# A change to a kernel

A Trainium2 kernel in raw Bass. Each change is traced through the code before it is run; then its result is given, and at the end why.

## The inputs

From the reference program:

~~~python
kernel_name = 'mk_adj_preln_d1_adj_r2_506873'
_drawn_inputs = setup_inputs
def setup_inputs(seed: int=0):
    np.random.seed(seed)
    _w = jnp.asarray
    def _rec_inputs():
        import jax
        import jax.numpy as jnp
        _gk = jax.random.key(seed)
        x = -0.000125 + 0.9999 * jax.random.normal(jax.random.fold_in(_gk, 1), (64, 128, 512), jnp.float32)
        _w = (1.0 + jnp.arange(128, dtype=jnp.float32)) ** (-0.5)
        _w = _w / _w.mean()
        _pij = jnp.clip(0.03125 * _w[:, None] * _w[None, :], 0.0, 1.0)
        _a = jax.random.uniform(jax.random.fold_in(_gk, 2), (128, 128)) < _pij
        adj = _a.astype(jnp.int32)
        return (x, adj)
    x, adj = _rec_inputs()
    def _L0_gnn_setup():
        import jax, jax.numpy as jnp
        import numpy as np
        B, N, E, H = (64, 256, 512, 16)
        DH = E // H
        key = jax.random.key(seed)
        ks = jax.random.split(key, 5)
        x = jax.random.normal(ks[0], (B, N, E), dtype=jnp.float32)
        Wqkv = jax.random.normal(ks[1], (E, 3 * E), dtype=jnp.float32) * 0.02
        bqkv = jnp.zeros((3 * E,), dtype=jnp.float32)
        Wproj = jax.random.normal(ks[2], (E, E), dtype=jnp.float32) * 0.02
        bproj = jnp.zeros((E,), dtype=jnp.float32)
        adj = jax.random.randint(ks[3], (N, N), 0, 2, dtype=jnp.int32)
        return {'x': x, 'Wqkv': Wqkv, 'bqkv': bqkv, 'Wproj': Wproj, 'bproj': bproj, 'adj': adj}
    _L0_gnn_all = _L0_gnn_setup()
    _L0_gnn_in = {k: v for k, v in _L0_gnn_all.items() if k in ('Wqkv', 'bqkv', 'Wproj', 'bproj')}
    del _L0_gnn_all
    return {'x': x, 'adj': adj, 'L0_gnn_Wqkv': _L0_gnn_in['Wqkv'], 'L0_gnn_bqkv': _L0_gnn_in['bqkv'], 'L0_gnn_Wproj': _L0_gnn_in['Wproj'], 'L0_gnn_bproj': _L0_gnn_in['bproj']}
def setup_inputs(seed=0):
    import zlib
    import numpy as np
    out = dict(_drawn_inputs(seed))
    spreads = {'L0_gnn_bqkv': (0.0, 0.1), 'L0_gnn_bproj': (0.0, 0.1)}
    factors = {}
    for name, (base, spread) in spreads.items():
        noise = np.random.default_rng([zlib.crc32(name.encode()), seed]).standard_normal(out[name].shape)
        drawn = base * np.exp(spread * noise) if base else spread * noise
        out[name] = jnp.asarray(drawn.astype(out[name].dtype))
    for name, factor in factors.items():
        out[name] = (out[name] * factor).astype(out[name].dtype)
    return out
~~~

## The kernel

This version passes the check below. Parts that the changes do not touch are left out, as marked.

~~~python
from contextlib import ExitStack
import concourse.bass as bass
from concourse import mybir
F32 = mybir.dt.float32
F32R = mybir.dt.float32r
I32 = mybir.dt.int32
ALU = mybir.AluOpType
ACT = mybir.ActivationFunctionType
AX_X = mybir.AxisListType.X
P = 128
HEADS = 16
EPS = 1e-5
MASKED = 2.0 ** 126
GROUP = 4
QUADRANT = 32
UNROLL = 2
def wait(engine, semaphore, value):
    if isinstance(value, int) and value <= 0:
        return
    engine.wait_ge(semaphore, value)
def graph_attention_block(nc, x, adj, w_qkv, b_qk_columns, b_v_columns, w_proj, b_proj, out):
    BATCHES, N, E = x.shape
    GROUPS = BATCHES // GROUP
    CHUNKS = E // P
    HPC = HEADS // CHUNKS
    DH = E // HEADS
    SCALE = float(DH) ** -0.5
    assert N == P and DH == QUADRANT and CHUNKS == GROUP and GROUPS % UNROLL == 0
    with ExitStack() as ctx:
        def sb(name, shape, dt=F32):
            return ctx.enter_context(nc.sbuf_tensor(name, shape, dt))
        def bank(name):
            return ctx.enter_context(nc.psum_tensor(name, [P, 512], F32))
        def sem(name):
            return ctx.enter_context(nc.semaphore(name))
# ... lines 36 to 39 left out
        bqk = sb("bqk", [P, 2 * CHUNKS])
# ... lines 41 to 45 left out
        x_in = sb("x_in", [P, 2, E])
# ... lines 47 to 52 left out
        q_pairs = sb("q_pairs", [P, 2, CHUNKS, 2, GROUP * N], F32R)
        kt = sb("kt", [P, 2, CHUNKS, GROUP * N])
        v = sb("v", [P, 2 * GROUP, E])
        kdiag_hi = sb("kdiag_hi", [P, CHUNKS, 2, 2, N], F32R)
        kdiag_lo = sb("kdiag_lo", [P, CHUNKS, 2, 2, N], F32R)
# ... lines 58 to 61 left out
        pt = sb("pt", [P, CHUNKS, HPC * N])
        yt_hi = sb("yt_hi", [P, CHUNKS, N], F32R)
        yt_lo = sb("yt_lo", [P, CHUNKS, N], F32R)
        residual = sb("residual", [P, 2, E])
        ps_scores = [bank("ps_scores0"), bank("ps_scores1")]
        ps_pt = [bank("ps_pt0"), bank("ps_pt1")]
        ps_qk = bank("ps_qk")
        ps_vo = bank("ps_vo")
        ps_ht = bank("ps_ht")
        ps_yt = bank("ps_yt")
        def q_bank(attention):
            return ps_qk if attention else ps_scores[0]
        def ht_bank(i, t):
            return (ps_ht, ps_yt, ps_vo, ps_pt[0])[t] if isinstance(i, int) and i == 0 else ps_ht
# ... lines 76 to 81 left out
        zeroed = sem("zeroed")
# ... lines 83 to 89 left out
        stats_ready = sem("stats_ready")
# ... lines 91 to 98 left out
        kt_ready = sem("kt_ready")
        q_in_psum = sem("q_in_psum")
        q_hi_ready = sem("q_hi_ready")
        q_ready = sem("q_ready")
        v_in_psum = sem("v_in_psum")
        v_ready = sem("v_ready")
        kdiag_hi_ready = sem("kdiag_hi_ready")
        kdiag_shifted_ready = sem("kdiag_shifted_ready")
        kdiag_ready = sem("kdiag_ready")
        scores_in_psum = sem("scores_in_psum")
        scores_masked = sem("scores_masked")
# ... lines 110 to 114 left out
        pt_ready = sem("pt_ready")
        pv_done = sem("pv_done")
        yt_hi_ready = sem("yt_hi_ready")
        yt_ready = sem("yt_ready")
        proj_in_psum = sem("proj_in_psum")
        res_biased = sem("res_biased")
        out_ready = sem("out_ready")
        def part(w, n):
            return w[:, :, n * E:(n + 1) * E]
# ... lines 124 to 129 left out
        W_K, W_Q, W_V, W_PROJ = range(4)
        pieces = [(W_K, slice(0, P)), (W_Q, slice(0, P)), (W_V, slice(0, E)),
                  (W_K, slice(P, E)), (W_Q, slice(P, E)), (W_PROJ, slice(0, E))]
        K_FIRST, Q_FIRST, V_ALL, K_REST, Q_REST, PROJ_ALL = range(6)
        adj_int = pt[:, 0, 0:P].bitcast(I32)
        def x_arrival(i, t):
            slot = t % 2
            if isinstance(i, int) and i == 0:
                return (x_in[:, slot, :], x_loaded[slot], 16) if t < 2 else (residual[:, slot, :], early_x_loaded[slot], 16)
            return x_in[:, slot, :], x_loaded[slot], 16 * (2 * i + t // 2)
        HALF = P // 2
        def half(jj):
            return slice(HALF * jj, HALF * (jj + 1))
        def spread(j, shifted):
            quadrant = (j + 2) % 4 if shifted else j
            return slice(QUADRANT * quadrant, QUADRANT * (quadrant + 1)), j // 2, j % 2
        def by_head(tile):
            return tile.rearrange("p (h n) -> p h n", h=HPC)
        def pipeline(engine, step, attention_step):
            first, last = 3, GROUPS - 1
            turns = (last - first + 1) // UNROLL
            for i in range(first):
                for t in range(GROUP):
                    step(i, t, i % 2, i < GROUPS, 1 <= i, 2 <= i, i == 2 and t == 0)
            with engine.Fori(first, first + turns * UNROLL, UNROLL) as base:
                for u in range(UNROLL):
                    for t in range(GROUP):
                        step(base + u, t, (first + u) % 2, True, True, True, False)
            for i in range(first + turns * UNROLL, GROUPS + 1):
                for t in range(GROUP):
                    step(i, t, i % 2, i < GROUPS, True, True, False)
            for t in range(GROUP):
                attention_step(GROUPS + 1, t, (GROUPS + 1) % 2)
        def has_next(i, t):
            return not isinstance(i, int) or 0 <= 4 * (i - 2) + t + 1 < BATCHES
        def group_steps(i, t):
            return 4 * (i - 1) if t < GROUP - 1 else 4 * i
        block = ctx.enter_context(nc.Block())
        @block.sync
        def _(sp):
            def load_x(i, t):
                f = 4 * i + t
                tile, loaded, _ = x_arrival(i, t)
                if not (isinstance(i, int) and i == 0):
                    sp.wait_ge(ht_in_psum, f - 1)
                sp.dma_start(tile, x[bass.ds(f, 1)].rearrange("b n e -> (b n) e")).then_inc(loaded, 16)
            def store(b, slot):
                sp.wait_ge(out_ready, b + 1)
                sp.dma_start(out[bass.ds(b, 1)].rearrange("b n e -> (b n) e"), residual[:, slot, :]).then_inc(stored[slot], 16)
            def load_weights(n):
                source = w_proj if n == W_PROJ else w_qkv[:, (E, 0, 2 * E)[n]:(2 * E, E, 3 * E)[n]]
                sp.dma_start(weights[n][0], source.rearrange("(k p) n -> p k n", p=P)).then_inc(w_loaded[n], 16)
# ... lines 182 to 185 left out
            sp.dma_start(adj_int, adj).then_inc(consts_loaded, 16)
            sp.dma_start(bqk[:, :], b_qk_columns).then_inc(consts_loaded, 16)
            sp.dma_start(bv[:, :], b_v_columns).then_inc(consts_loaded, 16)
            sp.dma_start(out_bias[:, :], b_proj.to_broadcast([P, E])).then_inc(consts_loaded, 16)
            load_weights(W_V)
            load_weights(W_PROJ)
            def step(i, t, par, front, middle, attention, opening):
                slot = t % 2
                if front and not (isinstance(i, int) and i == 0):
                    load_x(i, t)
                if attention:
                    a = 4 * (i - 2) + t
                    earlier = isinstance(i, int) and i == 2 and t < 2
                    if not earlier:
                        store(a - 2, slot)
                        sp.wait_ge(stored[slot], 16 * (2 * (i - 2) + t // 2))
                    sp.dma_start(residual[:, slot, :], x[bass.ds(a, 1)].rearrange("b n e -> (b n) e")).then_inc(res_loaded[slot], 16)
            pipeline(sp, step, lambda i, t, par: step(i, t, par, False, False, True, False))
            for b in (BATCHES - 2, BATCHES - 1):
                store(b, b % 2)
            for slot in range(2):
                sp.wait_ge(stored[slot], 16 * (BATCHES // 2))
        @block.gpsimd
        def _(pool):
            nc.gpsimd.memset(identity[:, :], 0.0).then_inc(zeroed, 1)
            nc.gpsimd.memset(minus_half[:, :], -0.5).then_inc(zeroed, 1)
            pool.wait_ge(zeroed, 2)
            nc.gpsimd.affine_select(out=identity[:, :], in_=identity[:, :], compare_op=ALU.not_equal, fill=1.0, base=0,
                                    pattern=[[-1, P]], channel_multiplier=1).then_inc(identity_ready, 1)
            nc.gpsimd.memset(kdiag_hi[:, :, :, :, :].bitcast(F32), 0.0).then_inc(zeroed, 1)
            nc.gpsimd.memset(kdiag_lo[:, :, :, :, :].bitcast(F32), 0.0).then_inc(zeroed, 1)
            def inverse_std(f, slot):
                pool.wait_ge(eps_added, f + 1)
                nc.gpsimd.tensor_tensor(rstd[:, slot, :], var_eps[:, slot, :], minus_half[:, :], ALU.pow).then_inc(rstd_ready, 1)
            def bias_residual(i, t):
                slot = t % 2
                pool.wait_ge(res_loaded[slot], 16 * (2 * (i - 2) + t // 2 + 1))
                pool.wait_ge(out_bias_ready, 1)
                nc.gpsimd.tensor_tensor(residual[:, slot, :], residual[:, slot, :], out_bias[:, :],
                                        ALU.add).then_inc(res_biased, 1)
            def normalise_probs(a, c):
                pool.wait_ge(inv_sum_ready, 4 * a + c + 1)
                heads = slice(HPC * c, HPC * (c + 1))
                nc.gpsimd.tensor_tensor(by_head(probs[:, c, :]), by_head(probs[:, c, :]),
                                        inv_sum[:, heads].unsqueeze(2).to_broadcast([P, HPC, N]),
                                        ALU.mult).then_inc(probs_ready, 1)
            def step(i, t, par, front, middle, attention, opening):
                a = 4 * (i - 2) + t
                if attention:
                    if not opening:
                        bias_residual(i, t)
                    normalise_probs(a, 0)
                if front:
                    inverse_std(4 * i + t, t % 2)
                if attention:
                    normalise_probs(a, 1)
                    normalise_probs(a, 2)
                    normalise_probs(a, 3)
                    if opening:
                        bias_residual(i, t)
            def attention_step(i, t, par):
                a = 4 * (i - 2) + t
                for c in range(CHUNKS):
                    normalise_probs(a, c)
                bias_residual(i, t)
            pipeline(pool, step, attention_step)
        @block.scalar
        def _(act):
            def split_high(piece):
                n, columns = pieces[piece]
                act.wait_ge(w_loaded[n], 16)
                stage, high, _ = weights[n]
                nc.scalar.activation(high[:, :, columns], stage[:, :, columns], ACT.Copy).then_inc(w_hi_ready, 1)
            def exp_chunk(a, c):
                act.wait_ge(neg_max_ready, 4 * a + c + 1)
                for h in range(HPC * c, HPC * (c + 1)):
                    tile = probs[:, c, N * (h % HPC):N * (h % HPC + 1)]
                    last = nc.scalar.activation(tile, tile, ACT.Exp, bias=neg_max[:, h:h + 1], scale=-1.0, accum_out=row_sum[:, h:h + 1])
                last.then_inc(exp_ready, 1)
            def keep_v(m, i, t, par):
                act.wait_ge(v_in_psum, m + 1)
                wait(act, pv_done, 16 * (i - 2))
                nc.scalar.activation(v[:, GROUP * (1 - par) + t, :], ps_vo[:, :], ACT.Copy).then_inc(v_ready, 1)
            def pt_chunk(a, c):
                act.wait_ge(pt_in_psum, 4 * a + c + 1)
                wait(act, pv_done, 4 * a)
                nc.scalar.activation(pt[:, c, :], ps_pt[c % 2][:, :], ACT.Copy).then_inc(pt_ready, 1)
            def spread_shifted(a, i, t, par, quadrants, first):
                npar, nt = (par if t < 3 else 1 - par, (t + 1) % GROUP)
                if first:
                    wait(act, scores_in_psum, 4 * (a + 1))
                    act.wait_ge(zeroed, 4)
                    act.wait_ge(kt_ready, group_steps(i, t))
                for j in quadrants:
                    rows, jj, block = spread(j, True)
                    nc.scalar.activation(kdiag_hi[rows, :, jj, block, :],
                                         kt[QUADRANT * j:QUADRANT * (j + 1), npar, :, N * nt:N * (nt + 1)],
                                         ACT.Copy).then_inc(kdiag_shifted_ready, 1)
            def yt_high(a):
                act.wait_ge(pv_done, 4 * (a + 1))
                wait(act, proj_in_psum, a)
                nc.scalar.activation(yt_hi[:, :, :], ps_yt[:, :].rearrange("p (c n) -> p c n", c=CHUNKS),
                                     ACT.Copy).then_inc(yt_hi_ready, 1)
            def step(i, t, par, front, middle, attention, opening):
                f, m, a = 4 * i + t, 4 * (i - 1) + t, 4 * (i - 2) + t
                if attention:
                    exp_chunk(a, 0)
                if middle:
                    if isinstance(i, int) and i == 1 and t == 0:
                        act.wait_ge(consts_loaded, 64)
                    act.wait_ge(k_in_psum, m + 1)
                    wait(act, kdiag_ready, 16 * (i - 2))
                    nc.scalar.activation(kt[:, 1 - par, t, :], ps_qk[:, :], ACT.Identity,
                                         bias=bqk[:, CHUNKS + t:CHUNKS + t + 1]).then_inc(kt_ready, 1)
                if attention:
                    exp_chunk(a, 1)
                    exp_chunk(a, 2)
                    exp_chunk(a, 3)
                    pt_chunk(a, 0)
                if has_next(i, t):
                    spread_shifted(a, i, t, par, (0, 1), True)
                if attention:
                    pt_chunk(a, 1)
                if has_next(i, t):
                    spread_shifted(a, i, t, par, (2, 3), False)
                if middle:
                    act.wait_ge(q_in_psum, m + 1)
                    wait(act, scores_in_psum, 16 * (i - 2))
                    for jj in range(2):
                        nc.scalar.activation(q_pairs[half(jj), 1 - par, t, jj, :], q_bank(attention)[half(jj), :], ACT.Identity,
                                             bias=bqk[half(jj), t:t + 1]).then_inc(q_hi_ready, 1)
                if attention:
                    pt_chunk(a, 2)
                    pt_chunk(a, 3)
                if front:
                    act.wait_ge(ht_in_psum, f + 1)
                    wait(act, v_in_psum, 4 * (i - 1))
                    nc.scalar.activation(ht_hi[:, par, :, N * t:N * (t + 1)], ht_bank(i, t)[:, :].rearrange("p (k n) -> p k n", k=CHUNKS),
                                         ACT.Relu).then_inc(ht_hi_ready, 1)
                if attention:
                    yt_high(a)
                if middle:
                    keep_v(m, i, t, par)
                if isinstance(i, int):
                    for piece in {(0, 1): (K_FIRST,), (0, 2): (Q_FIRST,), (0, 3): (V_ALL, K_REST, Q_REST),
                                  (1, 0): (PROJ_ALL,)}.get((i, t), ()):
                        split_high(piece)
            def attention_step(i, t, par):
                a = 4 * (i - 2) + t
                exp_chunk(a, 0)
                if t > 0:
                    yt_high(a - 1)
                exp_chunk(a, 1)
                exp_chunk(a, 2)
                exp_chunk(a, 3)
                if has_next(i, t):
                    spread_shifted(a, i, t, par, (0, 1), True)
                pt_chunk(a, 0)
                if has_next(i, t):
                    spread_shifted(a, i, t, par, (2, 3), False)
                pt_chunk(a, 1)
                pt_chunk(a, 2)
                pt_chunk(a, 3)
            pipeline(act, step, attention_step)
            yt_high(BATCHES - 1)
        @block.vector
        def _(dve):
            def row_stats(i, t):
                tile, loaded, count = x_arrival(i, t)
                dve.wait_ge(loaded, count)
                nc.vector.bn_stats(stats[:, :], tile).then_inc(stats_ready, 1)
            def moments(f, slot):
                nc.vector.bn_aggr(mean_var[:, slot, :], stats[:, :]).then_inc(moments_ready, 1)
                dve.wait_ge(moments_ready, f + 1)
                nc.vector.tensor_scalar(var_eps[:, slot, :], mean_var[:, slot, 1:2], EPS, None, ALU.add).then_inc(eps_added, 1)
            def normalise(i, t):
                f, slot = 4 * i + t, t % 2
                dve.wait_ge(rstd_ready, f + 1)
                rows = x_arrival(i, t)[0]
                nc.vector.tensor_scalar(rows, rows, mean_var[:, slot, 0:1], rstd[:, slot, :],
                                        ALU.subtract, ALU.mult).then_inc(normed_ready, 1)
            def split_low(piece):
                n, columns = pieces[piece]
                dve.wait_ge(w_hi_ready, piece + 1)
                stage, high, low = weights[n]
                nc.vector.tensor_tensor(low[:, :, columns], stage[:, :, columns], high[:, :, columns].bitcast(F32),
                                        ALU.subtract).then_inc(w_ready, 1)
            def low_ht(i, t, par):
                f = 4 * i + t
                dve.wait_ge(ht_hi_ready, f + 1)
                nc.vector.scalar_tensor_tensor(out=ht_lo[:, par, :, N * t:N * (t + 1)],
                                               in0=ht_bank(i, t)[:, :].rearrange("p (k n) -> p k n", k=CHUNKS), scalar=0.0,
                                               in1=ht_hi[:, par, :, N * t:N * (t + 1)].bitcast(F32),
                                               op0=ALU.max, op1=ALU.subtract).then_inc(ht_ready, 1)
            def widen_bv():
                dve.wait_ge(consts_loaded, 64)
                wide = bv[:, :].unsqueeze(2).to_broadcast([P, CHUNKS, P])
                nc.vector.tensor_copy(yt_hi[:, :, :], wide).then_inc(bv_wide_ready, 1)
                dve.wait_ge(bv_wide_ready, 1)
                nc.vector.tensor_tensor(yt_lo[:, :, :], wide, yt_hi[:, :, :].bitcast(F32), ALU.subtract).then_inc(bv_wide_ready, 1)
            def make_out_bias():
                dve.wait_ge(bv_projected, 1)
                nc.vector.tensor_tensor(out_bias[:, :], ps_yt[:, :], out_bias[:, :], ALU.add).then_inc(out_bias_ready, 1)
            def make_mask():
                dve.wait_ge(consts_loaded, 64)
                dve.wait_ge(identity_ready, 1)
                nc.vector.tensor_tensor(mask_bias[:, :], adj_int, identity[:, :], ALU.add).then_inc(mask_step, 1)
                dve.wait_ge(mask_step, 1)
                nc.vector.tensor_scalar(mask_bias[:, :], mask_bias[:, :], 0.0, None, ALU.is_gt).then_inc(mask_step, 1)
                dve.wait_ge(mask_step, 2)
                nc.vector.tensor_scalar(mask_bias[:, :], mask_bias[:, :], 1.0, -MASKED, ALU.subtract, ALU.mult).then_inc(mask_step, 1)
                dve.wait_ge(mask_step, 3)
            def masked_max(a, c):
                dve.wait_ge(scores_in_psum, 4 * a + c + 1)
                wait(dve, pt_in_psum, 4 * a + c - 3)
                nc.vector.scalar_tensor_tensor(out=by_head(probs[:, c, :]), in0=by_head(ps_scores[c % 2][:, :]), scalar=-SCALE,
                                               in1=mask_bias[:, :].unsqueeze(1).to_broadcast([P, HPC, N]),
                                               op0=ALU.mult, op1=ALU.add).then_inc(scores_masked, 1)
                heads = slice(HPC * c, HPC * (c + 1))
                dve.wait_ge(scores_masked, 4 * a + c + 1)
                nc.vector.tensor_reduce(neg_max[:, heads], by_head(probs[:, c, :]), AX_X, ALU.min).then_inc(neg_max_ready, 1)
            def invert_sum(a, c):
                heads = slice(HPC * c, HPC * (c + 1))
                dve.wait_ge(exp_ready, 4 * a + c + 1)
                nc.vector.reciprocal(inv_sum[:, heads], row_sum[:, heads]).then_inc(inv_sum_ready, 1)
            def add_residual(b, slot):
                dve.wait_ge(proj_in_psum, b + 1)
                dve.wait_ge(res_biased, b + 1)
                nc.vector.tensor_tensor(residual[:, slot, :], ps_vo[:, :], residual[:, slot, :], ALU.add).then_inc(out_ready, 1)
            def spread_high(a, i, t, par):
                npar, nt = (par if t < 3 else 1 - par, (t + 1) % GROUP)
                dve.wait_ge(kt_ready, group_steps(i, t))
                wait(dve, scores_in_psum, 4 * (a + 1))
                dve.wait_ge(zeroed, 4)
                for j in range(HPC):
                    rows, jj, block = spread(j, False)
                    nc.vector.tensor_copy(kdiag_hi[rows, :, jj, block, :],
                                          kt[rows, npar, :, N * nt:N * (nt + 1)]).then_inc(kdiag_hi_ready, 1)
            def spread_low(a, t, par):
                npar, nt = (par if t < 3 else 1 - par, (t + 1) % GROUP)
                for j in range(HPC):
                    rows, jj, block = spread(j, False)
                    dve.wait_ge(kdiag_hi_ready, 4 * (a + 1) + j + 1)
                    nc.vector.tensor_tensor(kdiag_lo[rows, :, jj, block, :], kt[rows, npar, :, N * nt:N * (nt + 1)],
                                            kdiag_hi[rows, :, jj, block, :].bitcast(F32),
                                            ALU.subtract).then_inc(kdiag_ready, 1)
            def yt_low(a):
                dve.wait_ge(yt_hi_ready, a + 1)
                nc.vector.tensor_tensor(yt_lo[:, :, :], ps_yt[:, :].rearrange("p (c n) -> p c n", c=CHUNKS),
                                        yt_hi[:, :, :].bitcast(F32), ALU.subtract).then_inc(yt_ready, 1)
            def first_front():
                def rows(t):
                    row_stats(0, t)
                    dve.wait_ge(stats_ready, t + 1)
                    moments(t, t % 2)
                rows(0)
                rows(1)
                normalise(0, 0)
                rows(2)
                normalise(0, 1)
                rows(3)
                normalise(0, 2)
                low_ht(0, 0, 0)
                normalise(0, 3)
                low_ht(0, 1, 0)
                split_low(K_FIRST)
                low_ht(0, 2, 0)
                split_low(Q_FIRST)
                low_ht(0, 3, 0)
                split_low(V_ALL)
                split_low(K_REST)
                split_low(Q_REST)
            def step(i, t, par, front, middle, attention, opening):
                f, m, a = 4 * i + t, 4 * (i - 1) + t, 4 * (i - 2) + t
                if not middle:
                    if t == 0:
                        first_front()
                    return
                if attention:
                    masked_max(a, 0)
                if front:
                    row_stats(i, t)
                if attention:
                    masked_max(a, 1)
                if front:
                    dve.wait_ge(stats_ready, f + 1)
                if attention:
                    invert_sum(a, 0)
                if front:
                    moments(f, t % 2)
                if attention:
                    masked_max(a, 2)
                    invert_sum(a, 1)
                    masked_max(a, 3)
                    invert_sum(a, 2)
                if has_next(i, t):
                    spread_high(a, i, t, par)
                if attention and not opening:
                    add_residual(a - 1, (t - 1) % 2)
                if attention:
                    invert_sum(a, 3)
                if has_next(i, t):
                    spread_low(a, t, par)
                if opening:
                    make_out_bias()
                if front:
                    normalise(i, t)
                for jj in range(2):
                    dve.wait_ge(q_hi_ready, 2 * m + jj + 1)
                    done = nc.vector.scalar_tensor_tensor(out=q_pairs[half(1 - jj), 1 - par, t, jj, :],
                                                          in0=q_bank(attention)[half(jj), :], scalar=bqk[half(jj), t:t + 1],
                                                          in1=q_pairs[half(jj), 1 - par, t, jj, :].bitcast(F32),
                                                          op0=ALU.add, op1=ALU.subtract)
                done.then_inc(q_ready, 1)
                if front:
                    low_ht(i, t, par)
                if isinstance(i, int) and (i, t) == (1, 0):
                    split_low(PROJ_ALL)
                if isinstance(i, int) and (i, t) == (1, 1):
                    widen_bv()
                    make_mask()
                if attention:
                    yt_low(a)
            def attention_step(i, t, par):
                a = 4 * (i - 2) + t
                masked_max(a, 0)
                masked_max(a, 1)
                invert_sum(a, 0)
                masked_max(a, 2)
                if t > 0:
                    yt_low(a - 1)
                invert_sum(a, 1)
                masked_max(a, 3)
                invert_sum(a, 2)
                if has_next(i, t):
                    spread_high(a, i, t, par)
                invert_sum(a, 3)
                if has_next(i, t):
                    spread_low(a, t, par)
                add_residual(a - 1, (t - 1) % 2)
# ... lines 526 to 529 left out
        def _(pe):
            pe.wait_ge(identity_ready, 1)
            def three_passes(out_tile, stationary, moving, ks, first, last):
                (s_hi, s_lo), (m_hi, m_lo) = stationary, moving
                for k in ks:
                    for n, (s, m) in enumerate(((s_hi, m_hi), (s_hi, m_lo), (s_lo, m_hi))):
                        done = nc.tensor.matmul(out_tile, s(k), m(k), start=(first and k == ks[0] and n == 0),
                                                stop=(last and k == ks[-1] and n == 2))
                return done
            def projection(out_tile, stationary, moving, half):
                ks = list(range(CHUNKS // 2)) if half == 0 else list(range(CHUNKS // 2, CHUNKS))
                return three_passes(out_tile, stationary, moving, ks, half == 0, half == 1)
            def parts(hi, lo, at):
                return (lambda k: at(hi, k)), (lambda k: at(lo, k))
            def qk_half(bank, i, t, par, offset, half):
                return projection(bank[:, :],
                                  parts(wqkv_hi, wqkv_lo, lambda w, k: w[:, k, offset + P * t:offset + P * (t + 1)]),
                                  parts(ht_hi, ht_lo, lambda h, k: h[:, 1 - par, k, :]), half)
            def k_half(i, t, par, half, attention, opening):
                m = 4 * (i - 1) + t
                if half == 0:
                    if isinstance(i, int) and i == 1 and t < 2:
                        pe.wait_ge(w_ready, (K_FIRST, K_REST)[t] + 1)
                    if t == 0:
                        pe.wait_ge(ht_ready, 4 * i)
                    if attention and not opening:
                        pe.wait_ge(q_ready, m)
                    else:
                        wait(pe, kt_ready, m)
                done = qk_half(ps_qk, i, t, par, E, half)
                if half == 1:
                    done.then_inc(k_in_psum, 1)
            def q_half(i, t, par, half, attention):
                m = 4 * (i - 1) + t
                if half == 0:
                    if isinstance(i, int) and i == 1 and t < 2:
                        pe.wait_ge(w_ready, (Q_FIRST, Q_REST)[t] + 1)
                    if attention:
                        pe.wait_ge(kt_ready, m + 1)
                    else:
                        wait(pe, q_ready, m)
                done = qk_half(q_bank(attention), i, t, par, 0, half)
                if half == 1:
                    done.then_inc(q_in_psum, 1)
            def v_half(i, t, par, half, after_projection):
                if isinstance(i, int) and i == 1 and t == 0 and half == 0:
                    pe.wait_ge(w_ready, V_ALL + 1)
                if half == 0 and after_projection:
                    pe.wait_ge(out_ready, 4 * (i - 2) + t)
                elif half == 0:
                    wait(pe, v_ready, 4 * (i - 1) + t)
                done = projection(ps_vo[:, :],
                                  parts(ht_hi, ht_lo, lambda h, k: h[:, 1 - par, k, N * t:N * (t + 1)]),
                                  parts(wqkv_hi, wqkv_lo, lambda w, k: w[:, k, 2 * E:3 * E]), half)
                if half == 1:
                    done.then_inc(v_in_psum, 1)
            def proj_half(b, vs, half):
                if half == 0:
                    pe.wait_ge(yt_ready, b + 1)
                    pe.wait_ge(v_ready, vs)
                done = projection(ps_vo[:, :], parts(yt_hi, yt_lo, lambda y, k: y[:, k, :]),
                                  parts(wproj_hi, wproj_lo, lambda w, k: w[:, k, :]), half)
                if half == 1:
                    done.then_inc(proj_in_psum, 1)
            def scores(i, t, par, c):
                a = 4 * (i - 2) + t
                if c == 0:
                    pe.wait_ge(kdiag_ready, 4 * (a + 1))
                    pe.wait_ge(kdiag_shifted_ready, 4 * (a + 1))
                    if t == 0:
                        pe.wait_ge(q_ready, 4 * (i - 1))
                wait(pe, scores_masked, 4 * a + c - 1)
                for jj in range(2):
                    q_tile = q_pairs[:, par, c, jj, N * t:N * (t + 1)]
                    pair = ps_scores[c % 2][:, 2 * N * jj:2 * N * (jj + 1)]
                    nc.tensor.matmul(pair, q_tile, kdiag_hi[:, c, jj, :, :], start=True, stop=False)
                    last = nc.tensor.matmul(pair, q_tile, kdiag_lo[:, c, jj, :, :], start=False, stop=True)
                last.then_inc(scores_in_psum, 1)
            def transpose_probs(a, c):
                pe.wait_ge(probs_ready, 4 * a + c + 1)
                wait(pe, pt_ready, 4 * a + c - 1)
                for j in range(HPC):
                    last = nc.tensor.transpose(ps_pt[c % 2][:, N * j:N * (j + 1)], probs[:, c, N * j:N * (j + 1)], identity[:, :])
                last.then_inc(pt_in_psum, 1)
            def pv(i, t, par, c):
                a = 4 * (i - 2) + t
                if c == 0:
                    if isinstance(a, int) and a == 0:
                        pe.wait_ge(out_bias_ready, 1)
                    pe.wait_ge(v_ready, a + 1)
                    wait(pe, yt_ready, a)
                pe.wait_ge(pt_ready, 4 * a + c + 1)
                for j in range(HPC):
                    h = HPC * c + j
                    last = nc.tensor.matmul(ps_yt[QUADRANT * j:QUADRANT * (j + 1), N * c:N * (c + 1)],
                                            v[:, GROUP * par + t, DH * h:DH * (h + 1)],
                                            pt[:, c, N * j:N * (j + 1)], start=True, stop=True)
                last.then_inc(pv_done, 1)
            def transpose_rows(i, t):
                f = 4 * i + t
                pe.wait_ge(normed_ready, f + 1)
                if not (isinstance(i, int) and i == 0):
                    pe.wait_ge(ht_ready, f)
                for k in range(CHUNKS):
                    last = nc.tensor.transpose(ht_bank(i, t)[:, N * k:N * (k + 1)], x_arrival(i, t)[0][:, P * k:P * (k + 1)], identity[:, :])
                last.then_inc(ht_in_psum, 1)
            def project_bv():
                pe.wait_ge(w_ready, PROJ_ALL + 1)
                pe.wait_ge(bv_wide_ready, 2)
                last = three_passes(ps_yt[:, :], parts(yt_hi, yt_lo, lambda y, k: y[:, k, :]),
                                    parts(wproj_hi, wproj_lo, lambda w, k: w[:, k, :]), list(range(CHUNKS)), True, True)
                last.then_inc(bv_projected, 1)
            def step(i, t, par, front, middle, attention, opening):
                a, v_steps = 4 * (i - 2) + t, 4 * (i - 1) + t
                if not attention:
                    if middle:
                        k_half(i, t, par, 0, attention, opening)
                        k_half(i, t, par, 1, attention, opening)
                        q_half(i, t, par, 0, attention)
                        q_half(i, t, par, 1, attention)
                        v_half(i, t, par, 0, False)
                        v_half(i, t, par, 1, False)
                    transpose_rows(i, t)
                    return
                scores(i, t, par, 0)
                k_half(i, t, par, 0, attention, opening)
                scores(i, t, par, 1)
                k_half(i, t, par, 1, attention, opening)
                scores(i, t, par, 2)
                if not opening:
                    proj_half(a - 1, v_steps, 0)
                scores(i, t, par, 3)
                if not opening:
                    proj_half(a - 1, v_steps, 1)
                else:
                    project_bv()
                q_half(i, t, par, 0, attention)
                transpose_probs(a, 0)
                q_half(i, t, par, 1, attention)
                transpose_probs(a, 1)
                v_half(i, t, par, 0, not opening)
                transpose_probs(a, 2)
                transpose_probs(a, 3)
                v_half(i, t, par, 1, not opening)
                if front:
                    transpose_rows(i, t)
                pv(i, t, par, 0)
                pv(i, t, par, 1)
                pv(i, t, par, 2)
                pv(i, t, par, 3)
            def attention_step(i, t, par):
                a = 4 * (i - 2) + t
                scores(i, t, par, 0)
                if t > 0:
                    pv(i, t - 1, par, 1)
                    transpose_probs(a - 1, 3)
                scores(i, t, par, 1)
                if t > 0:
                    pv(i, t - 1, par, 2)
                    pv(i, t - 1, par, 3)
                scores(i, t, par, 2)
                scores(i, t, par, 3)
                transpose_probs(a, 0)
                proj_half(a - 1, BATCHES, 0)
                transpose_probs(a, 1)
                proj_half(a - 1, BATCHES, 1)
                transpose_probs(a, 2)
                pv(i, t, par, 0)
                if t == GROUP - 1:
                    pv(i, t, par, 1)
                    transpose_probs(a, 3)
                    pv(i, t, par, 2)
                    pv(i, t, par, 3)
            pipeline(pe, step, attention_step)
            proj_half(BATCHES - 1, BATCHES, 0)
            proj_half(BATCHES - 1, BATCHES, 1)
def kernel(x, adj, L0_gnn_Wqkv, L0_gnn_bqkv, L0_gnn_Wproj, L0_gnn_bproj):
    import numpy as np
    import concourse.bacc as bacc
    from concourse.bass_utils import run_bass_kernel_spmd
    e = L0_gnn_Wproj.shape[0]
    bqkv = np.asarray(L0_gnn_bqkv)
    arrays = {
        "x": np.ascontiguousarray(x),
        "adj": np.ascontiguousarray(adj),
        "w_qkv": np.ascontiguousarray(L0_gnn_Wqkv),
        "b_qk_columns": np.ascontiguousarray(bqkv[:2 * e].reshape(2 * e // P, P).T),
        "b_v_columns": np.ascontiguousarray(bqkv[2 * e:].reshape(e // P, P).T),
# ... lines 718 to 721 left out
    args = [nc.dram_tensor(f"in_{name}", a.shape, mybir.dt.from_np(a.dtype), kind="ExternalInput").ap()
            for name, a in arrays.items()]
    out = nc.dram_tensor("out_0", arrays["x"].shape, F32, kind="ExternalOutput").ap()
# ... lines 725 to 728 left out
~~~

## The check

Each version is built for the chip and then run in the instruction-level simulator with its race detector on. The run must end, and the outputs must be finite and agree with the reference within bounds. A version can fail by a data race, a semaphore race, a deadlock, NaN or inf, wrong values, a read of memory that it has not written, or a refusal by the build. The simulator fills memory that was never written with NaN and refuses most reads of bytes that still belong to an earlier tile.

## Change 1, to the kernel above

~~~diff
--- before.py
+++ after.py
@@ -161,7 +161,11 @@
             for t in range(GROUP):
                 attention_step(GROUPS + 1, t, (GROUPS + 1) % 2)
         def has_next(i, t):
-            return not isinstance(i, int) or 0 <= 4 * (i - 2) + t + 1 < BATCHES
+            return not isinstance(i, int) or 0 <= 4 * (i - 2) + t + 1 < BATCHES - GROUP
+        def is_last_middle(i):
+            return isinstance(i, int) and i == GROUPS
+        def q_whole(c):
+            return x_in[:, c, :] if c < 2 else kt[:, GROUPS % 2, c, :]
         def group_steps(i, t):
             return 4 * (i - 1) if t < GROUP - 1 else 4 * i
         block = ctx.enter_context(nc.Block())
@@ -311,7 +315,13 @@
                 if middle:
                     act.wait_ge(q_in_psum, m + 1)
                     wait(act, scores_in_psum, 16 * (i - 2))
-                    for jj in range(2):
+                    if is_last_middle(i):
+                        if t == 2:
+                            act.wait_ge(kdiag_ready, 4 * (BATCHES - GROUP))
+                            act.wait_ge(kdiag_shifted_ready, 4 * (BATCHES - GROUP))
+                        nc.scalar.activation(q_whole(t), q_bank(attention)[:, :], ACT.Identity,
+                                             bias=bqk[:, t:t + 1]).then_inc(q_hi_ready, 2)
+                    for jj in range(2 if not is_last_middle(i) else 0):
                         nc.scalar.activation(q_pairs[half(jj), 1 - par, t, jj, :], q_bank(attention)[half(jj), :], ACT.Identity,
                                              bias=bqk[half(jj), t:t + 1]).then_inc(q_hi_ready, 1)
                 if attention:
@@ -337,12 +347,8 @@
                     yt_high(a - 1)
                 exp_chunk(a, 1)
                 exp_chunk(a, 2)
+                pt_chunk(a, 0)
                 exp_chunk(a, 3)
-                if has_next(i, t):
-                    spread_shifted(a, i, t, par, (0, 1), True)
-                pt_chunk(a, 0)
-                if has_next(i, t):
-                    spread_shifted(a, i, t, par, (2, 3), False)
                 pt_chunk(a, 1)
                 pt_chunk(a, 2)
                 pt_chunk(a, 3)
@@ -490,13 +496,129 @@
                     make_out_bias()
                 if front:
                     normalise(i, t)
-                for jj in range(2):
+                for jj in range(2 if not is_last_middle(i) else 0):
                     dve.wait_ge(q_hi_ready, 2 * m + jj + 1)
                     done = nc.vector.scalar_tensor_tensor(out=q_pairs[half(1 - jj), 1 - par, t, jj, :],
                                                           in0=q_bank(attention)[half(jj), :], scalar=bqk[half(jj), t:t + 1],
                                                           in1=q_pairs[half(jj), 1 - par, t, jj, :].bitcast(F32),
                                                           op0=ALU.add, op1=ALU.subtract)
-                done.then_inc(q_ready, 1)
+                if not is_last_middle(i):
+                    done.then_inc(q_ready, 1)
+                if front:
+                    low_ht(i, t, par)
+                if isinstance(i, int) and (i, t) == (1, 0):
+                    split_low(PROJ_ALL)
+                if isinstance(i, int) and (i, t) == (1, 1):
+                    widen_bv()
+                    make_mask()
+                if attention:
+                    yt_low(a)
+            def attention_step(i, t, par):
+                a = 4 * (i - 2) + t
+                if t == 0:
+                    masked_max(a, 0)
+                masked_max(a, 1)
+                invert_sum(a, 0)
+                masked_max(a, 2)
+                if t > 0:
+                    yt_low(a - 1)
+                invert_sum(a, 1)
+                masked_max(a, 3)
+                invert_sum(a, 2)
+                add_residual(a - 1, (t - 1) % 2)
+                if t < GROUP - 1:
+                    masked_max(a + 1, 0)
+                invert_sum(a, 3)
+            def add_residual(b, slot):
+                dve.wait_ge(proj_in_psum, b + 1)
+                dve.wait_ge(res_biased, b + 1)
+                nc.vector.tensor_tensor(residual[:, slot, :], ps_vo[:, :], residual[:, slot, :], ALU.add).then_inc(out_ready, 1)
+            def spread_high(a, i, t, par):
+                npar, nt = (par if t < 3 else 1 - par, (t + 1) % GROUP)
+                dve.wait_ge(kt_ready, group_steps(i, t))
+                wait(dve, scores_in_psum, 4 * (a + 1))
+                dve.wait_ge(zeroed, 4)
+                for j in range(HPC):
+                    rows, jj, block = spread(j, False)
+                    nc.vector.tensor_copy(kdiag_hi[rows, :, jj, block, :],
+                                          kt[rows, npar, :, N * nt:N * (nt + 1)]).then_inc(kdiag_hi_ready, 1)
+            def spread_low(a, t, par):
+                npar, nt = (par if t < 3 else 1 - par, (t + 1) % GROUP)
+                for j in range(HPC):
+                    rows, jj, block = spread(j, False)
+                    dve.wait_ge(kdiag_hi_ready, 4 * (a + 1) + j + 1)
+                    nc.vector.tensor_tensor(kdiag_lo[rows, :, jj, block, :], kt[rows, npar, :, N * nt:N * (nt + 1)],
+                                            kdiag_hi[rows, :, jj, block, :].bitcast(F32),
+                                            ALU.subtract).then_inc(kdiag_ready, 1)
+            def yt_low(a):
+                dve.wait_ge(yt_hi_ready, a + 1)
+                nc.vector.tensor_tensor(yt_lo[:, :, :], ps_yt[:, :].rearrange("p (c n) -> p c n", c=CHUNKS),
+                                        yt_hi[:, :, :].bitcast(F32), ALU.subtract).then_inc(yt_ready, 1)
+            def first_front():
+                def rows(t):
+                    row_stats(0, t)
+                    dve.wait_ge(stats_ready, t + 1)
+                    moments(t, t % 2)
+                rows(0)
+                rows(1)
+                normalise(0, 0)
+                rows(2)
+                normalise(0, 1)
+                rows(3)
+                normalise(0, 2)
+                low_ht(0, 0, 0)
+                normalise(0, 3)
+                low_ht(0, 1, 0)
+                split_low(K_FIRST)
+                low_ht(0, 2, 0)
+                split_low(Q_FIRST)
+                low_ht(0, 3, 0)
+                split_low(V_ALL)
+                split_low(K_REST)
+                split_low(Q_REST)
+            def step(i, t, par, front, middle, attention, opening):
+                f, m, a = 4 * i + t, 4 * (i - 1) + t, 4 * (i - 2) + t
+                if not middle:
+                    if t == 0:
+                        first_front()
+                    return
+                if attention:
+                    masked_max(a, 0)
+                if front:
+                    row_stats(i, t)
+                if attention:
+                    masked_max(a, 1)
+                if front:
+                    dve.wait_ge(stats_ready, f + 1)
+                if attention:
+                    invert_sum(a, 0)
+                if front:
+                    moments(f, t % 2)
+                if attention:
+                    masked_max(a, 2)
+                    invert_sum(a, 1)
+                    masked_max(a, 3)
+                    invert_sum(a, 2)
+                if has_next(i, t):
+                    spread_high(a, i, t, par)
+                if attention and not opening:
+                    add_residual(a - 1, (t - 1) % 2)
+                if attention:
+                    invert_sum(a, 3)
+                if has_next(i, t):
+                    spread_low(a, t, par)
+                if opening:
+                    make_out_bias()
+                if front:
+                    normalise(i, t)
+                for jj in range(2 if not is_last_middle(i) else 0):
+                    dve.wait_ge(q_hi_ready, 2 * m + jj + 1)
+                    done = nc.vector.scalar_tensor_tensor(out=q_pairs[half(1 - jj), 1 - par, t, jj, :],
+                                                          in0=q_bank(attention)[half(jj), :], scalar=bqk[half(jj), t:t + 1],
+                                                          in1=q_pairs[half(jj), 1 - par, t, jj, :].bitcast(F32),
+                                                          op0=ALU.add, op1=ALU.subtract)
+                if not is_last_middle(i):
+                    done.then_inc(q_ready, 1)
                 if front:
                     low_ht(i, t, par)
                 if isinstance(i, int) and (i, t) == (1, 0):
@@ -552,7 +674,9 @@
                         pe.wait_ge(w_ready, (K_FIRST, K_REST)[t] + 1)
                     if t == 0:
                         pe.wait_ge(ht_ready, 4 * i)
-                    if attention and not opening:
+                    if is_last_middle(i) and t > 0:
+                        pe.wait_ge(q_hi_ready, 2 * m)
+                    elif attention and not opening:
                         pe.wait_ge(q_ready, m)
                     else:
                         wait(pe, kt_ready, m)
@@ -605,25 +729,35 @@
                     nc.tensor.matmul(pair, q_tile, kdiag_hi[:, c, jj, :, :], start=True, stop=False)
                     last = nc.tensor.matmul(pair, q_tile, kdiag_lo[:, c, jj, :, :], start=False, stop=True)
                 last.then_inc(scores_in_psum, 1)
+            def whole_scores(i, t, par, j):
+                a = 4 * (i - 2) + t
+                rows = slice(QUADRANT * j, QUADRANT * (j + 1))
+                pe.wait_ge(q_hi_ready, 2 * BATCHES)
+                pe.wait_ge(scores_masked, 4 * a + j - 1)
+                for c in range(CHUNKS):
+                    last = nc.tensor.matmul(ps_scores[j % 2][:, N * c:N * (c + 1)], q_whole(c)[rows, N * t:N * (t + 1)],
+                                            kt[rows, par, c, N * t:N * (t + 1)], start=True, stop=True)
+                last.then_inc(scores_in_psum, 1)
             def transpose_probs(a, c):
                 pe.wait_ge(probs_ready, 4 * a + c + 1)
                 wait(pe, pt_ready, 4 * a + c - 1)
                 for j in range(HPC):
                     last = nc.tensor.transpose(ps_pt[c % 2][:, N * j:N * (j + 1)], probs[:, c, N * j:N * (j + 1)], identity[:, :])
                 last.then_inc(pt_in_psum, 1)
-            def pv(i, t, par, c):
+            def pv(i, t, par, c, by_chunk=True):
                 a = 4 * (i - 2) + t
                 if c == 0:
                     if isinstance(a, int) and a == 0:
                         pe.wait_ge(out_bias_ready, 1)
                     pe.wait_ge(v_ready, a + 1)
                     wait(pe, yt_ready, a)
-                pe.wait_ge(pt_ready, 4 * a + c + 1)
+                pe.wait_ge(pt_ready, 4 * a + c + 1 if by_chunk else 4 * (a + 1))
                 for j in range(HPC):
                     h = HPC * c + j
                     last = nc.tensor.matmul(ps_yt[QUADRANT * j:QUADRANT * (j + 1), N * c:N * (c + 1)],
                                             v[:, GROUP * par + t, DH * h:DH * (h + 1)],
-                                            pt[:, c, N * j:N * (j + 1)], start=True, stop=True)
+                                            pt[:, c, N * j:N * (j + 1)] if by_chunk else pt[:, j, N * c:N * (c + 1)],
+                                            start=True, stop=True)
                 last.then_inc(pv_done, 1)
             def transpose_rows(i, t):
                 f = 4 * i + t
@@ -679,27 +813,22 @@
                 pv(i, t, par, 3)
             def attention_step(i, t, par):
                 a = 4 * (i - 2) + t
-                scores(i, t, par, 0)
-                if t > 0:
-                    pv(i, t - 1, par, 1)
-                    transpose_probs(a - 1, 3)
-                scores(i, t, par, 1)
-                if t > 0:
-                    pv(i, t - 1, par, 2)
-                    pv(i, t - 1, par, 3)
-                scores(i, t, par, 2)
-                scores(i, t, par, 3)
+                if t == 0:
+                    whole_scores(i, t, par, 0)
+                    whole_scores(i, t, par, 1)
+                whole_scores(i, t, par, 2)
+                whole_scores(i, t, par, 3)
+                proj_half(a - 1, BATCHES, 0)
                 transpose_probs(a, 0)
-                proj_half(a - 1, BATCHES, 0)
+                proj_half(a - 1, BATCHES, 1)
                 transpose_probs(a, 1)
-                proj_half(a - 1, BATCHES, 1)
+                if t < GROUP - 1:
+                    whole_scores(i, t + 1, par, 0)
+                    whole_scores(i, t + 1, par, 1)
                 transpose_probs(a, 2)
-                pv(i, t, par, 0)
-                if t == GROUP - 1:
-                    pv(i, t, par, 1)
-                    transpose_probs(a, 3)
-                    pv(i, t, par, 2)
-                    pv(i, t, par, 3)
+                transpose_probs(a, 3)
+                for c in range(CHUNKS):
+                    pv(i, t, par, c, by_chunk=False)
             pipeline(pe, step, attention_step)
             proj_half(BATCHES - 1, BATCHES, 0)
             proj_half(BATCHES - 1, BATCHES, 1)
~~~

### Trace

1. Hunks in order.
- `has_next` bound drops from 64 to 60. New `is_last_middle` (i == 16) and `q_whole(c)`: `x_in[:, 0/1, :]`, or `kt[:, 0, 2/3, :]`.
- ACT step: at i = 16 one full-bank Identity into `q_whole(t)`, `q_hi_ready` +2, extra waits at t == 2.
- ACT `attention_step`: spreads removed, `pt_chunk(a, 0)` before `exp_chunk(a, 3)`.
- DVE: q_lo skipped at i = 16; then a block holding a new `attention_step`, copies of helpers and a second `step`.
- PE: `k_half` wait, `whole_scores`, `pv(by_chunk)`, new `attention_step` order.

2. Which i values occur: 0 to 2 static, Fori 3 to 14, static 15 and 16, then `attention_step(17, t, 1)` with a = 60..63. For Fori values `isinstance(i, int)` fails, so `is_last_middle` is False and `has_next` True. At i = 16, `has_next` evaluates 57+t < 60: true for t = 0, 1, 2, false for 3. At i = 17 it is never true. Spreads therefore serve batches 0..59, and `kdiag_ready` and `kdiag_shifted_ready` each end at 240.

3. Does anyone need more than 240? `scores` waits 4(a+1), at most 240 with a = 59. The new ACT wait is 4*(64-4) = 240. The kt write at i = 16 waits 16*14 = 224. All are reachable.

4. DVE names: which `attention_step` runs? The insertion ends inside the second `step`; the untouched original `attention_step` text follows it and is defined last. So the new early `masked_max(a + 1, 0)` version is dead, as is the first `step`. The live DVE order at i = 17 is: max 0, max 1, inv 0, max 2, `yt_low(a-1)` if t > 0, inv 1, max 3, inv 2, inv 3, `add_residual(a-1)`. That does not match what PE was arranged for, so deadlock has to be traced.

5. t = 0, a = 60. PE ws0 waits `scores_masked` 239, ws1 240, both from batch 59. DVE max 0 gives 241, ws2 waits 241; ws3 waits 242 from max 1. `proj_half(59, 0)` waits `yt_ready` 60, done in step (16, 3), and `v_ready` 64. `transpose_probs(60, 0)` waits `probs_ready` 241: inv 0, after exp 0, which needs only max 0. ACT does exp 0, 1, 2, then `pt_chunk(60, 0)`, then exp 3. inv 2 needs exp 2, already ahead of that pt chunk. inv 3 needs exp 3, which needs transpose 0, already issued by PE without needing exp 3. No cycle.

6. Then PE issues ws for a = 61: part 0 waits 4*61-1 = 243 (max 2 of 60), part 1 waits 244 (max 3 of 60). DVE reaches max 3 after inv 1 only; its `pt_in_psum` wait is 240. Good. Transposes 2 and 3 wait inv 2 and inv 3; transpose 3 also waits `pt_ready` 242, supplied by `pt_chunk(60, 1)`. pv waits `pt_ready` 244.

7. t = 1, a = 61. DVE reaches max 0 only after `add_residual(59)`, which needs `proj_in_psum` 60, issued by PE ahead of transpose 1. ws2 waits 245, ws3 waits 246. `proj_half(60, 0)` waits `yt_ready` 61: `yt_low(60)` follows max 2 and needs `yt_high(60)`, which on ACT follows exp 0 and needs `pv_done` 244, already issued. t = 3 is the same without next scores; the tail projection needs `yt_low(63)`. Lines 526 to 529 are partly left out; the live `attention_step` is unchanged there, so what they complete is unchanged. Dead duplicates cost nothing.

8. Could the late `add_residual(a-1)` leave `ps_vo` overwritten? `proj_half(a)` waits `yt_low(a)`, which DVE issues after `add_residual(a-1)`; DVE is strict FIFO with its semaphore attached to the later instruction. It closes.

9. Does the q write clobber `x_in`? Last readers are bn_stats, normalise and `transpose_rows(15, t)`. ACT waited `ht_in_psum` 64 at (15, 3) before anything of i = 16, and `front` is False at 16, so no load arrives. Closed.

10. Does it clobber kt half 0? At i = 16 par is 0; group 14 spreads read `kt[:, 0]` up to t = 2. Chunk 2 is written only after both waits for 240, and `kdiag_ready` for j follows `kdiag_hi_ready`, so DVE's copies are done too. DVE's `spread_low` at t = 2 sits before anything depending on that ACT write: it needs inv 3 (exp 3, earlier on ACT) and `proj_in_psum` 58. No cycle. Chunk 3 follows.

11. `q_hi_ready`: 120 after m = 59, +2 each gives 122..128. `k_half` at t = 1 waits 122, t = 2 waits 124, t = 3 waits 126; each protects `ps_qk` until ACT has read q. At t = 0 `q_ready` 60 holds. DVE never waits it at i = 16. The Trainium skill gives compute increments as by 1; an increment of 2 from an ACT instruction is the one unusual form, and nothing states the build rejects it.

12. Is k visible to `whole_scores`? `q_half(16, 3)` made PE wait `kt_ready` 64; `q_hi_ready` 128 covers all four q chunks.

13. Layout. `whole_scores(j)` puts head 4c+j at columns N*c of `ps_scores[j % 2]`; probs chunk j, statistics column 4j+c and `pt[:, j, N*c]` follow it consistently through `by_head`. `pv` with `by_chunk=False` takes v columns of h = 4c+j and `pt[:, j, N*c:...]`, output quadrant j. Matches. v slot is 4*1+t, as `keep_v` wrote at par 0. The q bias is column t, K bias was added in kt. Scale stays in `masked_max`. Values agree.

14. Matmul legality: F32 by F32, 32 rows from partition 32j for both operands, 96 included; the Trainium skill lists 0/32/64/96 as row tiles. Different row tiles of one tiling mode must not write one bank and quadrant together: j and j+1 alternate banks, and j+2 waits `scores_masked` for the earlier j. Single matmuls with start=True at disjoint columns lose nothing.

15. probs reuse: `masked_max(a, c)` waits `pt_in_psum` 4a+c-3, the transpose of the same chunk for a-1. The pt rewrite waits `pv_done` 4a. `pv` into `ps_yt` waits `yt_ready` a. Held.

16. Weighing: the mis-placed DVE block looks like a fault but leaves a live order that satisfies every PE and ACT wait. The riskiest access is ACT writing `kt[:, 0, 2, :]`, closed by `act.wait_ge(kdiag_ready, 4 * (BATCHES - GROUP))` together with `act.wait_ge(kdiag_shifted_ready, 4 * (BATCHES - GROUP))`. Residual doubt rests on the increment of 2 and the row tile at partition 96. Forecast: it passes.

Verdict before the run: it passes the check (chance of passing: 88 in 100).

### Result

The version passed the check.

## Why change 1 passed

A near version failed with a data race:

~~~text
PsumBankConflict: PSUM bank conflict (core 0): PE WRITE(ps_scores0) and the earlier PE WRITE(ps_scores0) both use PSUM bank 0, partitions 0-31, and nothing orders them: the earlier instruction is PE instruction #6161 and engine PE is only synchronized with PE instructions through #6138. PSUM collision: two Tensor Engine matmuls from different row tiles (stationary operands at SBUF partitions 0 and 32, tiling mode 32x128) write the same PSUM bank quadrant (partitions 0-127 and 0-127) without ordering. The PE array runs different row tiles of one tiling mode concurrently; on trn2 this is NRT error 1004 (PSUM_COLLISION) at 4 or more fp32 columns per matmul and silently wrong sums at 1-2 columns [cut]
~~~

From that version to this one:

~~~diff
--- before.py
+++ after.py
@@ -730,11 +730,11 @@
                     last = nc.tensor.matmul(pair, q_tile, kdiag_lo[:, c, jj, :, :], start=False, stop=True)
                 last.then_inc(scores_in_psum, 1)
-            def whole_scores(i, t, par, c):
+            def whole_scores(i, t, par, j):
                 a = 4 * (i - 2) + t
+                rows = slice(QUADRANT * j, QUADRANT * (j + 1))
                 pe.wait_ge(q_hi_ready, 2 * BATCHES)
-                pe.wait_ge(scores_masked, 4 * a + c - 1)
-                for j in range(HPC):
-                    rows = slice(QUADRANT * j, QUADRANT * (j + 1))
-                    last = nc.tensor.matmul(ps_scores[c % 2][:, N * j:N * (j + 1)], q_whole(c)[rows, N * t:N * (t + 1)],
+                pe.wait_ge(scores_masked, 4 * a + j - 1)
+                for c in range(CHUNKS):
+                    last = nc.tensor.matmul(ps_scores[j % 2][:, N * c:N * (c + 1)], q_whole(c)[rows, N * t:N * (t + 1)],
                                             kt[rows, par, c, N * t:N * (t + 1)], start=True, stop=True)
                 last.then_inc(scores_in_psum, 1)
@@ -745,5 +745,5 @@
                     last = nc.tensor.transpose(ps_pt[c % 2][:, N * j:N * (j + 1)], probs[:, c, N * j:N * (j + 1)], identity[:, :])
                 last.then_inc(pt_in_psum, 1)
-            def pv(i, t, par, c):
+            def pv(i, t, par, c, by_chunk=True):
                 a = 4 * (i - 2) + t
                 if c == 0:
@@ -752,10 +752,11 @@
                     pe.wait_ge(v_ready, a + 1)
                     wait(pe, yt_ready, a)
-                pe.wait_ge(pt_ready, 4 * a + c + 1)
+                pe.wait_ge(pt_ready, 4 * a + c + 1 if by_chunk else 4 * (a + 1))
                 for j in range(HPC):
                     h = HPC * c + j
                     last = nc.tensor.matmul(ps_yt[QUADRANT * j:QUADRANT * (j + 1), N * c:N * (c + 1)],
                                             v[:, GROUP * par + t, DH * h:DH * (h + 1)],
-                                            pt[:, c, N * j:N * (j + 1)], start=True, stop=True)
+                                            pt[:, c, N * j:N * (j + 1)] if by_chunk else pt[:, j, N * c:N * (c + 1)],
+                                            start=True, stop=True)
                 last.then_inc(pv_done, 1)
             def transpose_rows(i, t):
@@ -828,5 +829,5 @@
                 transpose_probs(a, 3)
                 for c in range(CHUNKS):
-                    pv(i, t, par, c)
+                    pv(i, t, par, c, by_chunk=False)
             pipeline(pe, step, attention_step)
             proj_half(BATCHES - 1, BATCHES, 0)
~~~

The risk lies in the new 32-row matmuls. `q_whole(c)[rows, ...]` starts at partition 32j, so each j is a different row tile, and the PE may run row tiles of one tiling mode at once.

In the near version `whole_scores` fixed `c` and looped j inside, writing all four row tiles into `ps_scores[c % 2]` with no wait between them. The message names stationary operands at partitions 0 and 32, mode 32x128, both writing `ps_scores0`. This is likely j = 0 and j = 1 of one call.

The new version fixes j per call and loops `c`, so all four matmuls into `ps_scores[j % 2]` share one row tile. The next tile for that bank is j + 2, behind `pe.wait_ge(scores_masked, 4 * a + j - 1)`. For a = 60, j = 2 that is 241, reached only after the j = 0 scores were complete and DVE had read them. Part 0 of a = 61 waits 243, the mask of part 2.

A bank now holds heads 4c + j, so `pv` must read `pt[:, j, N*c:N*(c+1)]` and wait for `4 * (a + 1)`; both are in place.

The deciding rule is in the message and in the Trainium skill's PSUM page: different row tiles of one tiling mode may not write one bank and quadrant unordered. The two agree.

The trace in hindsight. The forecast was right. Step 14 decided it: banks alternate between j and j+1, and j+2 waits for the earlier j's mask. It stated the rule the near run broke. Step 13 closed the head layout that the regrouping requires, and step 4 correctly found that the inserted DVE `attention_step` is dead. The pass settles, for build and simulator only, the doubts over `then_inc(q_hi_ready, 2)` and the row tile at partition 96; the chip is not run. Step 7 calls lines 526 to 529 partly left out, but they are left out whole: the waits inside `yt_low` and `add_residual` are printed, while the DVE calls that serve the tail projection are not, so that part rested on the lines being unchanged.

To carry over. When a matmul is cut to 32 contraction rows, list the row tile and PSUM bank of each consecutive matmul, and require a completed wait or an explicit drain wherever the row tile changes within one tiling mode and one bank and quadrant; if the cure regroups the outputs, follow the new index through to every consumer.
